# A change to a kernel

A Trainium2 kernel in raw Bass. Each change is traced through the code before it is run; then its result is given, and at the end why.

## The inputs

The reference program's inputs, by name, type and shape:

~~~text
x: float32 [8, 256, 512]
ctx_2048: float32 [8, 256, 512]
L0_xattn_ssm_kernel: float32 [32, 512]
L0_xattn_D: float32 [32]
L0_ffn_w1: float32 [2048, 512]
L0_ffn_b1: float32 [2048]
L0_ffn_w2: float32 [512, 2048]
L0_ffn_b2: float32 [512]
L1_xattn_context_lens: int32 [1]
L1_xattn_Wq: float32 [512, 512]
L1_xattn_bq: float32 [512]
L1_xattn_gq: float32 [512]
L1_xattn_Wk: float32 [512, 512]
L1_xattn_bk: float32 [512]
L1_xattn_gk: float32 [512]
L1_xattn_Wv: float32 [512, 512]
L1_xattn_bv: float32 [512]
L1_xattn_Wk_img: float32 [512, 512]
L1_xattn_bk_img: float32 [512]
L1_xattn_gk_img: float32 [512]
L1_xattn_Wv_img: float32 [512, 512]
L1_xattn_bv_img: float32 [512]
L1_xattn_Wo: float32 [512, 512]
L1_xattn_bo: float32 [512]
L1_ffn_wa: float32 [512, 16]
L1_ffn_rg: float32 [16, 512, 256]
L1_ffn_rgb: float32 [16, 256]
L1_ffn_rw1: float32 [16, 512, 256]
L1_ffn_rb1: float32 [16, 256]
L1_ffn_rw2: float32 [16, 256, 512]
L1_ffn_rb2: float32 [16, 512]
L1_ffn_sg: float32 [2, 512, 256]
L1_ffn_sgb: float32 [2, 256]
L1_ffn_sw1: float32 [2, 512, 256]
L1_ffn_sb1: float32 [2, 256]
L1_ffn_sw2: float32 [2, 256, 512]
L1_ffn_sb2: float32 [2, 512]
~~~

## The kernel

This version passes the check below. Parts that the changes do not touch are left out, as marked.

~~~python
from contextlib import ExitStack, contextmanager
import numpy as np
import concourse.bass as bass
from concourse import mybir
from concourse.alu_op_type import AluOpType as ALU
ACT = mybir.ActivationFunctionType
AX = mybir.AxisListType
F32 = mybir.dt.float32
BF16 = mybir.dt.bfloat16
I32 = mybir.dt.int32
U32 = mybir.dt.uint32
P = 128
B, S, D = 8, 256, 512
TOK = B * S
NT = TOK // P
DC = D // P
TPB = S // P
# ... lines 18 to 20 left out
H0 = S // HD0
# ... lines 22 to 29 left out
        self.engine, self.sem, self.start, self.n, self.i, self.per = engine, sem, 0, 0, None, 0
    def at(self):
        return self.start + self.n if self.i is None else self.i * self.per + (self.start + self.n)
    def __call__(self, instruction, wait=True):
# ... lines 34 to 47 left out
class Kernel:
    def __init__(self, nc, ins, out, scratch, ctx):
# ... lines 50 to 52 left out
        self.ident = sb("ident", [P, P], F32)
# ... lines 54 to 72 left out
def stage_constants(k):
    nc = k.nc
    with ExitStack() as ctx:
# ... lines 76 to 83 left out
        def _(pool):
            pool.memset(k.ident[:, :], 0.0).then_inc(zeroed, 1)
# ... lines 86 to 92 left out
            for m, base, step in ((k.ident, 0, -1), (k.ident_b, 0, -1), (k.reverse, 1 - P, 1)):
# ... lines 94 to 109 left out
def stage_ternary_weights(k):
# ... lines 111 to 113 left out
    with ExitStack() as ctx:
# ... lines 115 to 174 left out
        def _(dve):
# ... lines 176 to 181 left out
            for wi in range(2):
                dve.wait_ge(scaled, wi + 1)
                link(dve.tensor_scalar(raw[wi][:, :], raw[wi][:, :], ROUND - 1.0, ROUND + 1.0, ALU.max, ALU.min))
                dve.tensor_scalar(tern[wi][:, :], raw[wi][:, :], ROUND, None, ALU.subtract).then_inc(rounded, 1)
# ... lines 186 to 190 left out
def stage_transposes(k, ctxT, qT):
    nc = k.nc
    with ExitStack() as ctx:
        sb = lambda name, shape, dt: ctx.enter_context(nc.sbuf_tensor(name, shape, dt))
        c_in = [sb(f"c_in{i}", [P, D], F32) for i in range(4)]
        xn = [sb(f"xn{i}", [P, D], F32) for i in range(4)]
# ... lines 197 to 206 left out
        var_ready, rstd_ready, xn_ready, xn_used, dve_step = sem("t_var"), sem("t_rstd"), sem("t_xn"), sem("t_xnused"), sem("t_dve")
# ... lines 208 to 219 left out
        def _(pe):
            pe.sem_inc(c_used, 4)
            pe.sem_inc(xn_used, 4)
            with pe.Fori(0, NT // 4) as i:
                for j in range(4):
                    pe.wait_ge(c_loaded[j], i * 16 + 16)
                    pe.wait_ge(evacuated, i * 4 + (j + 1))
                    for c in range(DC):
                        last = pe.transpose(ps[j][:, c * P:(c + 1) * P], c_in[j][:, c * P:(c + 1) * P], k.ident[:, :])
# ... lines 229 to 231 left out
            with pe.Fori(0, NT // 4) as i:
                for j in range(4):
                    pe.wait_ge(xn_ready, i * 4 + (j + 1))
                    pe.wait_ge(evacuated, i * 4 + (NT + j + 1))
                    for c in range(DC):
                        last = pe.transpose(ps[j][:, c * P:(c + 1) * P], xn[j][:, (DC - 1 - c) * P:(DC - c) * P], k.ident[:, :])
# ... lines 238 to 248 left out
        def _(dve):
# ... lines 250 to 257 left out
            link(dve.tensor_tensor(diff[:, :], stats[:, :, 1], stats[:, :, 4], ALU.subtract))
# ... lines 259 to 264 left out
            with dve.Fori(0, NT // 4) as i:
                for j in range(4):
                    dve.wait_ge(transposed, i * 4 + (NT + j - 3))
                    t = bass.ds(i * 4 + j, 1)
                    dve.tensor_scalar(xn[j][:, ::-1], k.x[:, t, :], mean[:, t], rstd[:, t], ALU.subtract, ALU.mult)\
                       .then_inc(xn_ready, 1)
# ... lines 271 to 274 left out
def stage_long_conv(k, ctxT, qT, outT):
    nc = k.nc
    BP = B * PAIRS
    with ExitStack() as ctx:
# ... lines 279 to 326 left out
        def _(dve):
            dve.sem_inc(y_read, 2)
            with dve.Fori(0, H0 // 2) as i:
                for p in range(2):
# ... lines 331 to 346 left out
                    dve.tensor_reduce(o4[:, :, :, bass.ds(i * (2 * HD0) + p * HD0, HD0)], prod[p][:, :, :, :, :],
                                      AX.X, ALU.add).then_inc(reduced, 1)
def mean_var(link, dve, stats, mean, var, tmp, eps):
    link(dve.tensor_tensor(mean, stats[:, :, 1], stats[:, :, 4], ALU.add))
    link(dve.tensor_scalar(mean, mean, 0.5, None, ALU.mult))
    link(dve.tensor_tensor(tmp, stats[:, :, 1], stats[:, :, 4], ALU.subtract))
# ... lines 353 to 356 left out
def stage_ffn_entry(k, outT, mean, quant, dequant):
    nc = k.nc
    with ExitStack() as ctx:
# ... lines 360 to 365 left out
        staged, transposed, added, seen, dve_step, var_ready, r_ready = (
# ... lines 367 to 369 left out
        def _(pool):
# ... lines 371 to 374 left out
            for n, r in enumerate((r1, r2)):
                pool.wait_ge(var_ready, n + 1)
                pool.tensor_tensor(r[:, :], var[:, :], k.pow_half[:, :], ALU.pow).then_inc(r_ready, 1)
# ... lines 378 to 388 left out
        def _(dve):
            link = Link(dve, dve_step)
            dve.sem_inc(added, 4)
            with dve.Fori(0, NT // 4) as i:
                for j in range(4):
                    t = bass.ds(i * 4 + j, 1)
                    dve.wait_ge(transposed, i * 4 + (j + 5))
                    dve.tensor_tensor(k.x[:, t, :], k.x[:, t, :], ps[j][:, :].unsqueeze(1), ALU.add).then_inc(added, 1)
                    dve.wait_ge(added, i * 4 + (j + 5))
                    dve.bn_stats(stats[:, t, :], k.x[:, t, :]).then_inc(seen, 1)
                    dve.tensor_reduce(hi[:, t], k.x[:, t, :], AX.X, ALU.max).then_inc(seen, 1)
                    dve.tensor_reduce(lo[:, t], k.x[:, t, :], AX.X, ALU.min).then_inc(seen, 1)
# ... lines 401 to 403 left out
            link(dve.tensor_tensor(hi[:, :], hi[:, :], mean[:, :], ALU.subtract))
            link(dve.tensor_tensor(lo[:, :], mean[:, :], lo[:, :], ALU.subtract))
            link(dve.tensor_tensor(hi[:, :], hi[:, :], lo[:, :], ALU.max))
            dve.wait_ge(r_ready, 1)
            link(dve.tensor_scalar(tmp[:, :], var[:, :], LN_EPS, None, ALU.subtract))
# ... lines 409 to 412 left out
            dve.wait_ge(r_ready, 2)
# ... lines 414 to 420 left out
def stage_ffn(k, mean, quant, dequant):
    nc = k.nc
    with ExitStack() as ctx:
# ... lines 424 to 441 left out
        sem = lambda name: k.semaphore(("f_" + name))
# ... lines 443 to 448 left out
        qbT_psum, qbT_ready, y_psum, y_added, biased = (sem(n) for n in ("qbTp", "qbT", "yp", "ya", "biased"))
# ... lines 450 to 452 left out
        known = lambda n: isinstance(n, int)
        runs = lambda n, ahead: not known(n) or 0 <= n + ahead < NT
# ... lines 455 to 465 left out
        def _(dve):
            link = Link(dve, dve_step)
            dve.wait_ge(b_loaded, 32)
            def quantise_x(t, p):
                if not known(t) or t >= 2:
                    dve.wait_ge(qaT_psum, t - 1)
                link(dve.tensor_scalar(scaled[p][:, :], tile(t), one(mean, t), one(quant, t), ALU.subtract, ALU.mult))
                dve.tensor_scalar(qa[p][:, :], scaled[p][:, :], ROUND, ROUND, ALU.add, ALU.subtract).then_inc(qa_ready, 1)
            def add_bias1(t, p):
                dve.wait_ge(h_psum, t + 1)
                if not known(t) or t >= 2:
# ... lines 477 to 488 left out
            def scale_of(t, p):
                dve.wait_ge(centred, t + 1)
                link(dve.tensor_reduce(col(p, AMAX), h[p][:, :], AX.X, ALU.max, apply_absolute_value=True))
# ... lines 492 to 496 left out
            def round_h(t, p):
                dve.wait_ge(h_scaled, t + 1)
                dve.tensor_scalar(qb[p][:, :], h[p][:, :], ROUND, None, ALU.subtract).then_inc(qb_ready, 1)
            def add_y(t, p):
                dve.wait_ge(y_psum, t + 1)
                dve.wait_ge(biased, t + 1)
                dve.scalar_tensor_tensor(tile(t), psY[:, :].unsqueeze(1), col(p, DEQUANT), tile(t), ALU.mult, ALU.add)\
                   .then_inc(y_added, 1)
# ... lines 505 to 566 left out
        def _(pool):
            pool.memset(zeros[:, :], 0.0).then_inc(zeros_set, 1)
            pool.wait_ge(b_loaded, 32)
            def add_bias2(t, p):
                pool.wait_ge(qa_ready, t + 1)
                pool.tensor_tensor(tile(t), tile(t), b2[:, :].unsqueeze(1), ALU.add).then_inc(biased, 1)
# ... lines 573 to 585 left out
        def _(pe):
            def transpose_qa(t, p):
                pe.wait_ge(qa_ready, t + 1)
                if not known(t) or t:
# ... lines 590 to 593 left out
            def up(t, p):
                pe.wait_ge(qaT_ready, t + 1)
                if not known(t) or t:
# ... lines 597 to 602 left out
            def transpose_qb(t, p):
                pe.wait_ge(qb_ready, t + 1)
                for g in range(2):
                    if not known(t) or t:
# ... lines 607 to 610 left out
            def down(t, p):
                pe.wait_ge(qbT_ready, t * 2 + 2)
                if not known(t) or t:
                    pe.wait_ge(y_added, t)
# ... lines 615 to 617 left out
                last.then_inc(y_psum, 1)
# ... lines 619 to 639 left out
UNITS = HEADS // 2
# ... lines 641 to 645 left out
def known(n):
    return isinstance(n, int)
def three_products(pe, out, stationary, moving, first=True, last=True):
    for n, (a, b) in enumerate(((0, 0), (0, 1), (1, 0))):
        instruction = pe.matmul(out, stationary[a], moving[b], start=first and n == 0, stop=last and n == 2)
    return instruction
def stage_attention_weights(k, split, vectors, vbias, x_mean, x_rstd, sel):
    nc = k.nc
    names = ("L1_xattn_Wk_img", "L1_xattn_Wv_img", "L1_xattn_Wq", "L1_xattn_Wo")
    with ExitStack() as ctx:
# ... lines 656 to 661 left out
        sem = lambda name: k.semaphore(("w2_" + name))
# ... lines 663 to 701 left out
        def _(pe):
            pe.wait_ge(rows_loaded, 16 * 8)
            pe.transpose(ps[:, :], rows[:, :], k.ident[:, :]).then_inc(rows_turned, 1)
        @block.vector
        def _(dve):
# ... lines 707 to 712 left out
            for n in range(4):
                dve.wait_ge(high_ready, n + 1)
                dve.tensor_tensor(split[n][:, 1, :, :], raw[n % 2][:, :, :], split[n][:, 0, :, :], ALU.subtract).then_inc(low_ready, 1)
# ... lines 716 to 722 left out
def spread_on_diagonals(dve, k, diag, r):
    for t in range(TPB):
        last = dve.tensor_scalar(diag[:, t, :], k.ident[:, :], r[:, t:t + 1], None, ALU.mult)
    return last
KEY_INCS = 16 * 4
STACK_INCS = 16 * HC * 4
def stage_keys_values(k, ctxT, kw, vw, vectors, vbias, ks, v_hi, v_lo):
    nc = k.nc
    with ExitStack() as ctx:
        sb = lambda name, shape, dt: ctx.enter_context(nc.sbuf_tensor(name, shape, dt))
        c_hi = [sb(f"kv_chi{i}", [P, DC, S], BF16) for i in range(2)]
        c_lo = [sb(f"kv_clo{i}", [P, DC, S], BF16) for i in range(2)]
        u = [sb(f"kv_u{i}", [P, DC, S], F32) for i in range(2)]
        sq = sb("kv_sq", [P, DC, S], F32)
        v, r = (sb(f"kv_{n}", [P, TPB], F32) for n in ("v", "r"))
        diag = sb("kv_diag", [P, TPB, P], F32)
        kn = sb("kv_kn", [P, DC, S], F32)
        k_hi = [sb(f"kv_khi{i}", [P, DC, S], BF16) for i in range(2)]
        k_lo = [sb(f"kv_klo{i}", [P, DC, S], BF16) for i in range(2)]
        vf = [sb(f"kv_vf{i}", [P, D], F32) for i in range(2)]
        psK = [ctx.enter_context(nc.psum_tensor(f"ps_k{i}", [P, 2, S], F32)) for i in range(2)]
        psV = [ctx.enter_context(nc.psum_tensor(f"ps_v{i}", [P, D], F32)) for i in range(2)]
        psR = ctx.enter_context(nc.psum_tensor("ps_r", [P, 2, S], F32))
        sem = lambda name: k.semaphore(("k_" + name))
        c_high, c_low, k_psum, v_psum, squared, sum_psum, var_ready, r_ready, diag_ready, r_psum = (
# ... lines 748 to 751 left out
        at = lambda b: bass.ds(b * S, S)
# ... lines 753 to 756 left out
        def batches(engine, step, last=B - 1):
# ... lines 758 to 764 left out
        first = lambda b: known(b) and b == 0
        exists = lambda b: not known(b) or 0 <= b < B
        @block.gpsimd
        def _(pool):
            pool.memset(v_hi[:, :, :, HD:], 1.0)
            pool.memset(v_lo[:, :, :, HD:], 0.0)
            def step(b, p):
                pool.wait_ge(var_ready, b + 1)
                pool.tensor_tensor(r[:, :], v[:, :], k.pow_half[:, 0:TPB], ALU.pow).then_inc(r_ready, 1)
# ... lines 774 to 787 left out
        def _(act):
# ... lines 789 to 797 left out
            def squares(b, p):
                act.wait_ge(k_psum, b + 1)
                if not known(b) or b >= 2:
# ... lines 801 to 807 left out
            def products(b, p):
# ... lines 809 to 811 left out
                if not known(b) or b + 2 < B:
# ... lines 813 to 822 left out
        def _(dve):
            def split_context(b, p):
                dve.wait_ge(c_high, b + 1)
                dve.tensor_tensor(c_lo[p][:, :, :], ctxT[:, :, at(b)], c_hi[p][:, :, :], ALU.subtract).then_inc(c_low, 1)
# ... lines 827 to 831 left out
            def products(b, p):
                for t in range(2):
                    dve.wait_ge(v_psum, b * 2 + (t + 1))
                    if not known(b) or b:
                        dve.wait_ge(v_high, b * 2 + (t - 1))
                    dve.tensor_tensor(vf[t][:, :], psV[t][:, :], vbias[:, :], ALU.add).then_inc(v_full, 1)
                for t in range(2):
                    dve.wait_ge(v_high, b * 2 + (t + 1))
                    dve.tensor_tensor(vtile(v_lo, b, t), heads(vf[t][:, :]), vtile(v_hi, b, t), ALU.subtract)
                if not known(b) or b + 2 < B:
# ... lines 842 to 844 left out
                dve.wait_ge(r_ready, b + 1)
                spread_on_diagonals(dve, k, diag, r).then_inc(diag_ready, 1)
            def normalise(b, p):
                if not known(b) or b:
# ... lines 849 to 854 left out
                dve.tensor_tensor(k_lo[p][:, :, :], kn[:, :, :], k_hi[p][:, :, :], ALU.subtract).then_inc(k_low, 1)
# ... lines 856 to 859 left out
        def _(pe):
            def keys(b, p):
# ... lines 862 to 864 left out
                for f in range(DC):
                    for c in range(DC):
                        last = three_products(pe, psK[f // 2][:, f % 2, :],
# ... lines 868 to 870 left out
            def spread(b):
                pe.wait_ge(diag_ready, b + 1)
                pe.matmul(psR[:, 1, :], k.ones[:, :], diag[:, :, :].rearrange("p t q -> p (t q)"), start=True, stop=True)\
                  .then_inc(r_psum, 1)
            def values(b, p, t):
                if not first(b):
                    pe.wait_ge(v_full, b * 2 + (t - 1))
                for c in range(DC):
                    last = three_products(pe, psV[t][:, :], [a[p][:, c, t * P:(t + 1) * P] for a in (c_hi, c_lo)],
# ... lines 880 to 896 left out
def stage_attention(k, ks, v_hi, v_lo, qw, ow, vectors, x_mean, x_rstd, sel):
    nc = k.nc
    with ExitStack() as ctx:
# ... lines 900 to 902 left out
        xn = two("at_xn", [P, D], F32)
        x_hi, x_lo = sb("at_xhi", [P, DC, S], BF16), sb("at_xlo", [P, DC, S], BF16)
        qn, sq = sb("at_qn", [P, DC, S], F32), sb("at_sq", [P, DC, S], F32)
        v, r = (sb(f"at_{n}", [P, TPB], F32) for n in ("v", "r"))
        diag = sb("at_diag", [P, TPB, P], F32)
        q_hi, q_lo = sb("at_qhi", [P, DC, S], BF16), sb("at_qlo", [P, DC, S], BF16)
        qs = two("at_qs", [P, HC, DC, S], BF16)
        kb = two("at_kb", [P, HC, DC, S], BF16)
        negmax = two("at_negmax", [P, 4], F32)
        maxes = sb("at_maxes", [P, 2, P], BF16)
        maxT = sb("at_maxT", [P, 2, P], BF16)
        pf = two("at_pf", [P, 2, 2, S], F32)
        ph, pl = ([sb(f"at_{n}{i}", [P, 2, 2, S], BF16) for i in range(4)] for n in ("ph", "pl"))
        rden = sb("at_rden", [P, 4], F32)
        o = two("at_o", [P, 2, D], F32)
        o_hi, o_lo = sb("at_ohi", [P, DC, S], BF16), sb("at_olo", [P, DC, S], BF16)
        psS = ctx.enter_context(nc.psum_tensor("ps_s", [P, 2, 2, S], F32))
        psT = ctx.enter_context(nc.psum_tensor("ps_st", [P, 2, 2, S], F32))
        psM = ctx.enter_context(nc.psum_tensor("ps_m", [P, 2, P], BF16))
        psO = ctx.enter_context(nc.psum_tensor("ps_o", [P, 4, VC], F32))
        psP = [ctx.enter_context(nc.psum_tensor(f"ps_p{i}", [P, D], F32)) for i in range(2)]
        sem = lambda name: k.semaphore(("at_" + name))
        b_loaded, dve_step, maxes_zeroed = (sem(n) for n in ("bl", "dve", "mz"))
        s_psum, max_read, maxes_ready, m_psum, maxT_ready, st_psum, exped, p_high, p_low, o_psum, o_read = (
            sem(n) for n in ("sp", "mr", "mx", "mp", "mt", "stp", "ex", "ph", "pl", "op", "od"))
        xn_ready, biased, xt_psum, x_high, x_low, q_psum, squared, normed, q_high, q_low = (
            sem(n) for n in ("xn", "bi", "xtp", "xh", "xl", "qp", "sq", "no", "qh", "ql"))
        sum_psum, var_ready, r_ready, diag_ready, r_psum = (sem(n) for n in ("sup", "var", "rr", "di", "rp"))
        ot_psum, ot_high, ot_low, y_psum, y_added = (sem(n) for n in ("otp", "oth", "otl", "yp", "ya"))
# ... lines 932 to 934 left out
        xtile = lambda t: k.x[:, bass.ds(t, 1), :]
        one = lambda a, t: a[:, bass.ds(t, 1)]
        in_q = lambda b, ahead: not known(b) or 0 <= b + ahead < B
        in_g = lambda b, u, off: not known(b) or 0 <= b * UNITS + u + off < B * UNITS
# ... lines 939 to 941 left out
        def steps(engine, step, link=None, per=0):
# ... lines 943 to 951 left out
                    step(b, b % 2, u)
        @block.sync
        def _(sp):
            sp.dma_start(bo[:, :], broadcast_rows(k.ins["L1_xattn_bo"], D)).then_inc(b_loaded, 16)
            def step(b, p, u):
                if u == 2 and in_q(b, 1):
                    if not known(b) or b >= 1:
                        sp.wait_ge(st_psum, b * G)
                    sp.dma_start(kb[1 - p][:, :, :, :], ks[bass.ds(b + 1, 1), :, :, :, :].rearrange("o p h c s -> (o p) h c s"))\
                      .then_inc(k_loaded[1 - p], 16)
                if u == 3 and in_q(b, 1):
                    for j, part in enumerate((q_hi, q_hi, q_lo, q_lo)):
                        if j % 2 == 0:
                            sp.wait_ge((q_high, q_low)[j // 2], b + 2)
                        for h in range(HC):
                            sp.dma_start(qs[1 - p][j * HD:(j + 1) * HD, h, :, :], part[h * HD:(h + 1) * HD, :, :])\
                              .then_inc(stacked[1 - p], 16)
            steps(sp, step)
        @block.gpsimd
        def _(pool):
            pool.memset(maxes[:, :, :], 0.0).then_inc(maxes_zeroed, 1)
            pool.wait_ge(b_loaded, 16)
            def step(b, p, u):
                if u == 5 and in_q(b, 2):
                    for t in range(2):
                        pool.wait_ge(xn_ready, b * 2 + (4 + t + 1))
                        pool.tensor_tensor(xtile(b * 2 + (4 + t)), xtile(b * 2 + (4 + t)), bo[:, :].unsqueeze(1), ALU.add)\
                            .then_inc(biased, 1)
                if in_g(b, u, 0):
                    g = b * G + u
                    pool.wait_ge(p_high, g + 1)
                    pool.tensor_tensor(pl[u % 4][:, :, :, :], pf[u % 2][:, :, :, :], ph[u % 4][:, :, :, :], ALU.subtract)\
                        .then_inc(p_low, 1)
                if u == 0 and in_q(b, 1):
                    pool.wait_ge(var_ready, b + 2)
                    pool.tensor_tensor(r[:, :], v[:, :], k.pow_half[:, 0:TPB], ALU.pow).then_inc(r_ready, 1)
            steps(pool, step)
        @block.scalar
        def _(act):
            def biased_and_squared(q, c):
                act.wait_ge(q_psum, q * DC + (c + 1))
                if c == 0 and (not known(q) or q):
                    act.wait_ge(normed, q * DC)
                bias = vectors[:, ROWS["bq"] + c:ROWS["bq"] + c + 1]
                act.activation(qn[:, c, :], psP[1 - c % 2][:, 0:S], ACT.Identity, bias=bias).then_inc(squared, 1)
                act.activation(sq[:, c, :], psP[1 - c % 2][:, 0:S], ACT.Square, bias=bias).then_inc(squared, 1)
            def step(b, p, u):
                if u == 0 and in_q(b, 1):
                    biased_and_squared(b + 1, 2)
                    biased_and_squared(b + 1, 3)
                if u == 2 and in_q(b, 1):
                    act.wait_ge(normed, b * DC + 2 * DC)
                    if not known(b) or b + 1 >= 1:
                        act.wait_ge(stacked[p], stack_count(b, p))
                    act.activation(q_hi[:, :, :], qn[:, :, :], ACT.Copy).then_inc(q_high, 1)
                if u == 3 and in_q(b, -1):
                    for t in range(2):
                        act.wait_ge(ot_psum, b * 2 + (t - 1))
                        act.activation(o_hi[:, :, t * P:(t + 1) * P], psP[1 - t][:, :].rearrange("p (c t) -> p c t", c=DC),
                                       ACT.Copy).then_inc(ot_high, 1)
                if u == 6 and in_q(b, 2):
                    for t in range(2):
                        act.wait_ge(xt_psum, b * 2 + (4 + t + 1))
                        act.activation(x_hi[:, :, t * P:(t + 1) * P], psP[1 - t][:, :].rearrange("p (c t) -> p c t", c=DC),
                                       ACT.Copy).then_inc(x_high, 1)
                if u == 7 and in_q(b, 2):
                    biased_and_squared(b + 2, 0)
                    biased_and_squared(b + 2, 1)
                if in_g(b, u, 0):
                    g = b * G + u
                    act.wait_ge(st_psum, g + 1)
                    if not known(b) or g >= 2:
                        act.wait_ge(p_low, g - 1)
                    act.activation(pf[u % 2][:, :, :, :], psT[:, :, :, :], ACT.Exp, scale=SCORE_SCALE).then_inc(exped, 1)
                    act.wait_ge(exped, g + 1)
                    act.activation(ph[u % 4][:, :, :, :], pf[u % 2][:, :, :, :], ACT.Copy).then_inc(p_high, 1)
            steps(act, step)
        @block.vector
        def _(dve):
            link = Link(dve, dve_step)
# ... lines 1032 to 1049 stand in the diff
                if u == 3 and in_q(b, -1):
                    for t in range(2):
                        dve.wait_ge(ot_high, b * 2 + (t - 1))
                        half = slice(t * P, (t + 1) * P)
                        dve.tensor_tensor(o_lo[:, :, half], psP[1 - t][:, :].rearrange("p (c t) -> p c t", c=DC),
                                          o_hi[:, :, half], ALU.subtract).then_inc(ot_low, 1)
                if u == 6 and in_q(b, 2):
                    for t in range(2):
                        dve.wait_ge(x_high, b * 2 + (4 + t + 1))
# ... lines 1059 to 1067 stand in the diff
                    po = p if u >= 2 else 1 - p
                    link(dve.reciprocal(rden[:, :], psO[:, :, HD]))
                    dst = o[po][:, :, uo * 2 * HD:(uo + 1) * 2 * HD].rearrange("p q (j d) -> p j q d", j=2)
                    dve.tensor_tensor(dst, psO[:, :, 0:HD].rearrange("p (j q) d -> p j q d", j=2),
                                      rden[:, :].rearrange("p (j q) -> p j q", j=2).unsqueeze(3).broadcast_to([P, 2, 2, HD]),
                                      ALU.mult).then_inc(o_read, 1)
                if u == 0 and in_q(b, 1):
                    dve.wait_ge(sum_psum, b + 2)
                    dve.tensor_scalar(v[:, :], psP[0][:, 0:TPB], 1.0 / D, RMS_EPS, ALU.mult, ALU.add).then_inc(var_ready, 1)
                if u == 1 and in_q(b, 1):
                    dve.wait_ge(r_psum, b + 2)
# ... lines 1079 to 1090 stand in the diff
                        if not known(b) or b + 2 >= 1:
                            dve.wait_ge(xt_psum, tile - 1)
                        dve.tensor_scalar(xn[t][:, :], xtile(tile), one(x_mean, tile), one(x_rstd, tile),
                                          ALU.subtract, ALU.mult).then_inc(xn_ready, 1)
            steps(dve, step, link, 2 * (8 * 2))
        @block.tensor
        def _(pe):
            def scores(b, p, u, g):
                if u == 0:
                    pe.wait_ge(stacked[p], stack_count(b, p))
                    pe.wait_ge(k_loaded[p], b * 8 + 8 * (2 - p))
                if not known(g) or g:
                    pe.wait_ge(max_read, g)
                c, h0 = u // 2, 2 * (u % 2)
                for j in range(2):
                    for q in range(2):
                        last = pe.matmul(psS[:, j, q, :], qs[p][:, h0 + j, c, q * P:(q + 1) * P], kb[p][:, h0 + j, c, :],
                                         start=True, stop=True)
                last.then_inc(s_psum, 1)
            def turn_maxes(g):
                pe.wait_ge(maxes_ready, g + 1)
                if not known(g) or g:
                    pe.wait_ge(maxT_ready, g)
                for q in range(2):
                    last = pe.transpose(psM[:, q, :], maxes[:, q, :], k.ident_b[:, :])
                last.then_inc(m_psum, 1)
            def values(b, u, g):
                pe.wait_ge(p_low, g + 1)
                if not known(g) or g:
                    pe.wait_ge(o_read, g)
                for j in range(2):
                    for q in range(2):
                        cols = slice(q * P, (q + 1) * P)
                        for n, (pr, vv) in enumerate(((ph, v_hi), (ph, v_lo), (pl, v_hi))):
                            for kc in range(2):
                                last = pe.matmul(psO[:, 2 * j + q, :], pr[u % 4][:, j, kc, cols],
                                                 vv[:, bass.ds(b * 2 + kc, 1), 2 * u + j, :].rearrange("p o d -> p (o d)"),
                                                 start=(n == 0 and kc == 0), stop=(n == 2 and kc == 1))
                last.then_inc(o_psum, 1)
            def transposed_scores(b, p, u, g):
                pe.wait_ge(maxT_ready, g + 1)
                if not known(g) or g:
                    pe.wait_ge(exped, g)
                c, h0 = u // 2, 2 * (u % 2)
                for j in range(2):
                    for kc in range(2):
                        pe.matmul(psT[:, j, kc, :], kb[p][:, h0 + j, c, kc * P:(kc + 1) * P], qs[p][:, h0 + j, c, :],
                                  start=True, stop=False)
                        last = pe.matmul(psT[:, j, kc, :], sel[:, j, :], maxT[:, :, :].rearrange("p q t -> p (q t)"),
                                         start=False, stop=True)
# ... lines 1141 to 1152 stand in the diff
                if in_g(b, u, 0):
                    transposed_scores(b, p, u, g)
                if in_g(b, u, 2):
                    nb, np_, nu = (b, p, u + 2) if u + 2 < UNITS else (b + 1, 1 - p, u + 2 - UNITS)
# ... lines 1157 to 1162 stand in the diff
                if u == 0 and in_q(b, 1):
                    pe.wait_ge(squared, b * (2 * DC) + 4 * DC)
                    square_sums(pe, k, psP[0], sq).then_inc(sum_psum, 1)
                if u == 1 and in_q(b, 1):
                    pe.wait_ge(diag_ready, b + 2)
                    pe.matmul(psP[0][:, S:], k.ones[:, :], diag[:, :, :].rearrange("p t q -> p (t q)"), start=True, stop=True)\
                      .then_inc(r_psum, 1)
                if u == 2 and in_q(b, -1):
                    pe.wait_ge(o_read, b * G)
                    if in_q(b, 1):
                        pe.wait_ge(normed, b * DC + 2 * DC)
                    for t in range(2):
                        for c in range(DC):
                            last = pe.transpose(psP[1 - t][:, c * P:(c + 1) * P], o[1 - p][:, t, c * P:(c + 1) * P], k.ident[:, :])
# ... lines 1177 to 1195 stand in the diff
                if u == 7 and in_q(b, 2):
                    queries(b + 2, 2)
                    queries(b + 2, 3)
            steps(pe, step)
E_N = 16
SH_N = 2
FE = 256
F2 = FE // P
BLK = 256
ST = BLK // P
NBLK = (2 * TOK + E_N * (BLK - 1)) // BLK
FLOOR = 0.498
def stage_router(k, xf, xT_hi, xT_lo, xaff, sgu, sd):
    nc = k.nc
    with ExitStack() as ctx:
        sb = lambda name, shape, dt: ctx.enter_context(nc.sbuf_tensor(name, shape, dt))
        two = lambda name, shape, dt: [sb(f"{name}{i}", shape, dt) for i in range(2)]
        wa = sb("r_wa", [P, DC, E_N], F32)
        stats = sb("r_stats", [P, NT, 6], F32)
        mean, var, tmp, rstd = (sb(f"r_{n}", [P, NT], F32) for n in ("mean", "var", "tmp", "rstd"))
        xn, xT = two("r_xn", [P, D], F32), two("r_xT", [P, DC, P], F32)
        ex = sb("r_exp", [P, NT, E_N], F32)
        psX = [ctx.enter_context(nc.psum_tensor(f"ps_rx{i}", [P, D], F32)) for i in range(2)]
        psL = ctx.enter_context(nc.psum_tensor("ps_rl", [P, NT * E_N], F32))
        raw = [sb(f"r_raw{i}", [P, 1024], F32) for i in range(6)]
        w_loaded, w_high = [k.semaphore(f"r_w{i}") for i in range(6)], k.semaphore("r_whi")
        dst = [(sgu, e, m) for e in range(SH_N) for m in range(2)] + [(sd, e, 0) for e in range(SH_N)]
        place = lambda n, s: (dst[n][0][:, s, dst[n][1], dst[n][2], :] if n < 4 else dst[n][0][:, s, dst[n][1], :])
        sem = lambda name: k.semaphore(("r_" + name))
        wa_loaded, stat_done, dve_step, var_ready, rstd_ready, xn_ready, added, x_psum, xT_ready, x_high, x_low, logits, exped = (
            sem(n) for n in ("wa", "stat", "dve", "var", "rstd", "xn", "add", "xp", "xT", "xh", "xl", "log", "ex"))
        block = ctx.enter_context(nc.Block())
        row = lambda a, t: a[:, bass.ds(t, 1), :]
        cols = lambda a, t: a[:, :, bass.ds(t * P, P)]
        chunks = lambda a: a.rearrange("p (c t) -> p c t", c=DC)
        @block.sync
        def _(sp):
            sp.dma_start(wa[:, :, :], k.ins["L1_ffn_wa"].rearrange("(c p) e -> p c e", p=P)).then_inc(wa_loaded, 16)
            for n in range(6):
                src = k.ins[("L1_ffn_sg", "L1_ffn_sw1")[dst[n][2]] if n < 4 else "L1_ffn_sw2"][dst[n][1], :, :]
                sp.dma_start(raw[n][:, :].rearrange("p (c n) -> p c n", c=D // P if n < 4 else F2),
                             src.rearrange("(c p) n -> p c n", p=P)).then_inc(w_loaded[n], 16)
        @block.gpsimd
        def _(pool):
            pool.wait_ge(var_ready, 1)
            pool.tensor_tensor(rstd[:, :], var[:, :], k.pow_half[:, :], ALU.pow).then_inc(rstd_ready, 1)
            with pool.Fori(0, NT // 2) as i:
                for p in range(2):
                    t = i * 2 + p
                    pool.wait_ge(xn_ready, i * 4 + (2 * p + 2))
                    pool.tensor_tensor(row(k.x, t), row(k.x, t), xn[p][:, :].unsqueeze(1), ALU.add).then_inc(added, 1)
        @block.vector
        def _(dve):
            link = Link(dve, dve_step)
            for t in range(NT):
                dve.bn_stats(stats[:, t, :], k.x[:, t, :]).then_inc(stat_done, 1)
            dve.wait_ge(stat_done, NT)
            mean_var(link, dve, stats, mean[:, :], var[:, :], tmp[:, :], LN_EPS)
            dve.sem_inc(var_ready, 1)
            dve.wait_ge(rstd_ready, 1)
            def normalise(t, p):
                if not known(t) or t >= 2:
                    dve.wait_ge(added, t - 1)
                    dve.wait_ge(x_psum, t - 1)
                scale = (mean[:, bass.ds(t, 1)], rstd[:, bass.ds(t, 1)], ALU.subtract, ALU.mult)
                dve.tensor_scalar(xn[p][:, :], row(k.x, t), *scale).then_inc(xn_ready, 1)
                dve.tensor_scalar(row(xf, t), row(k.x, t), *scale).then_inc(xn_ready, 1)
            def split(t, p):
                dve.wait_ge(x_high, t + 1)
                dve.tensor_tensor(cols(xT_lo, t), xT[p][:, :, :], cols(xT_hi, t), ALU.subtract).then_inc(x_low, 1)
            normalise(0, 0)
            normalise(1, 1)
            with dve.Fori(0, NT // 2 - 1) as i:
                for p in range(2):
                    normalise(i * 2 + (p + 2), p)
                    split(i * 2 + p, p)
            for t in range(NT - 2, NT):
                split(t, t % 2)
            dve.wait_ge(exped, 1)
            link(dve.tensor_scalar(ex[:, :, :], ex[:, :, :], 1.0, None, ALU.add))
            dve.reciprocal(xaff[:, :, :], ex[:, :, :])
            for n in range(6):
                dve.wait_ge(w_high, n + 1)
                dve.tensor_tensor(place(n, 1), raw[n][:, :], place(n, 0), ALU.subtract)
        @block.tensor
        def _(pe):
            def turn(t, p):
                pe.wait_ge(xn_ready, t * 2 + 1)
                if not known(t) or t >= 2:
                    pe.wait_ge(xT_ready, t - 1)
                for c in range(DC):
                    last = pe.transpose(psX[p][:, c * P:(c + 1) * P], xn[p][:, c * P:(c + 1) * P], k.ident[:, :])
# ... lines 1288 to 1304 left out
        def _(act):
            act.sem_inc(logits, 2)
            act.sem_inc(x_low, 2)
            with act.Fori(0, NT // 2) as i:
                for p in range(2):
# ... lines 1310 to 1312 left out
                    act.wait_ge(x_low, i * 2 + (p + 1))
                    act.activation(xT[p][:, :, :], chunks(psX[p][:, :]), ACT.Copy).then_inc(xT_ready, 1)
                    act.wait_ge(xT_ready, t + 1)
                    act.activation(cols(xT_hi, t), xT[p][:, :, :], ACT.Copy).then_inc(x_high, 1)
# ... lines 1317 to 1321 left out
def stage_route_and_shared(k, xf, xT_hi, xT_lo, xaff, sgu, sd, slots, share, combine, wrow):
    nc = k.nc
    with ExitStack() as ctx:
# ... lines 1325 to 1333 left out
        both = sb("s_both", [P, NT, E_N], F32)
        before = sb("s_before", [P, P], F32)
# ... lines 1336 to 1349 left out
        sem = lambda name: k.semaphore(("s_" + name))
# ... lines 1351 to 1369 left out
        def _(dve):
# ... lines 1371 to 1379 left out
            for s in range(2):
                link(dve.tensor_tensor(hot[s][:, :, :], iota_e[:, :].unsqueeze(1).broadcast_to([P, NT, E_N]),
# ... lines 1382 to 1385 left out
            for s in range(2):
                link(dve.tensor_tensor(share[:, s, :], best[:, :, s], total[:, :], ALU.mult))
                link(dve.tensor_tensor(le[:, 0:NT, :] if s else combine[:, :, :], hot[s][:, :, :],
                                       share[:, s, :].unsqueeze(2).broadcast_to([P, NT, E_N]), ALU.mult))
# ... lines 1390 to 1399 left out
            link(dve.tensor_scalar(blocks[0][:, :], blocks[0][:, :], ROUND, ROUND, ALU.add, ALU.subtract))
# ... lines 1401 to 1406 left out
            link(dve.tensor_tensor(start[:, :], blocks[b][:, :], start[:, :], ALU.subtract))
            link(dve.tensor_tensor(pos[:, :, :], psR[:, 0, :].rearrange("p (t e) -> p t e", e=E_N), run[a][:, 0:NT, :], ALU.add))
            link(dve.tensor_scalar(blocks[b][:, :], start[:, :], float(BLK), None, ALU.mult))
            link(dve.tensor_tensor(pos[:, :, :], pos[:, :, :], blocks[b][:, :].unsqueeze(1).broadcast_to([P, NT, E_N]), ALU.add))
            for s in range(2):
                link(dve.tensor_tensor(both[:, :, :], pos[:, :, :], hot[s][:, :, :], ALU.mult))
                link(dve.tensor_reduce(slotf[:, s, :], both[:, :, :], AX.X, ALU.add))
            dve.tensor_copy(slots[:, :, :], slotf[:, :, :]).then_inc(slots_ready, 1)
            link(dve.tensor_tensor(le[:, :, :], start[:, :].unsqueeze(1).broadcast_to([P, NBLK, E_N]),
                                   iota_j[:, :].unsqueeze(2).broadcast_to([P, NBLK, E_N]), ALU.is_le))
            link(dve.tensor_reduce(wf[:, :], le[:, :, :], AX.X, ALU.add))
# ... lines 1418 to 1421 left out
            with dve.Fori(0, CH) as i:
                for e in range(SH_N):
# ... lines 1424 to 1430 left out
                    dve.tensor_tensor(y_lo[0][:, e, :, :], yf[e][:, :, :], y_hi[0][:, e, :, :], ALU.subtract).then_inc(y_low, 1)
                for s in range(ST):
                    dve.wait_ge(d_psum, i * ST + (s + 2))
                    x = k.x[:, bass.ds(i * ST + s, 1), :]
                    dve.tensor_tensor(x, x, psD[s][:, :].unsqueeze(1), ALU.add).then_inc(d_added, 1)
# ... lines 1436 to 1450 left out
        def _(pe):
# ... lines 1452 to 1458 left out
            def up(i, e):
                for ps, m in ((psG, 0), (psU, 1)):
                    for f in range(F2):
                        for c in range(DC):
                            col = c * FE + f * P
                            last = three_products(pe, ps[e][:, f, :], [sgu[:, s, e, m, col:col + P] for s in range(2)],
                                                  [a[:, c, bass.ds(i * BLK, BLK)] for a in (xT_hi, xT_lo)], c == 0, c == DC - 1)
                last.then_inc(gu_psum, 1)
            def down(i):
                for e in range(SH_N):
                    pe.wait_ge(y_low, i * SH_N + (e + 1 + SH_N))
                for s in range(ST):
                    pe.wait_ge(d_added, i * ST + (s + 1))
                    for e in range(SH_N):
                        for f in range(F2):
                            last = three_products(pe, psD[s][:, :], [a[0][:, e, f, s * P:(s + 1) * P] for a in (y_hi, y_lo)],
# ... lines 1475 to 1485 left out
def stage_experts(k, wrow):
    nc = k.nc
    with ExitStack() as ctx:
# ... lines 1489 to 1494 left out
        x_hi, x_lo = two("e_xhi", [P, DC, BLK], BF16), two("e_xlo", [P, DC, BLK], BF16)
# ... lines 1496 to 1502 left out
        sem = lambda name: k.semaphore(("e_" + name))
        up_loaded, down_loaded, biases_loaded, rows_loaded, stored = (
            [sem(f"{n}{i}") for i in range(2)] for n in ("ul", "dl", "bl", "rl", "st"))
        up_high, up_low, down_high, down_low, x_psum, x_high, x_low, gu_psum, gelu_done, y_full, y_high, y_low = (
# ... lines 1507 to 1525 left out
        exists = lambda j: not known(j) or 0 <= j < NBLK
        first = lambda j: known(j) and j < 2
# ... lines 1528 to 1580 left out
        def _(act):
# ... lines 1582 to 1589 left out
            def x_split(j, p):
                for s in range(ST):
# ... lines 1592 to 1594 left out
                    act.activation(x_hi[p][:, :, s * P:(s + 1) * P], psX[s][:, :].rearrange("p (c t) -> p c t", c=DC),
                                   ACT.Copy).then_inc(x_high, 1)
# ... lines 1597 to 1625 left out
        def _(dve):
# ... lines 1627 to 1641 left out
            def x_split(j, p):
                for s in range(ST):
                    dve.wait_ge(x_high, j * ST + (s + 1))
                    part = slice(s * P, (s + 1) * P)
                    dve.tensor_tensor(x_lo[p][:, :, part], psX[s][:, :].rearrange("p (c t) -> p c t", c=DC),
                                      x_hi[p][:, :, part], ALU.subtract).then_inc(x_low, 1)
            def y_split(j, p):
                dve.wait_ge(y_high, j + 1)
                dve.tensor_tensor(y_lo[p][:, :, :], yf[p][:, :, :], y_hi[p][:, :, :], ALU.subtract).then_inc(y_low, 1)
            def up_weights(j, p):
                for m in range(2):
                    dve.wait_ge(up_high, j * 2 + (m + 1))
                    dve.tensor_tensor(up_split(lo[m][p]), up_weight(raw[m][p]), up_split(hi[m][p]), ALU.subtract)\
                       .then_inc(up_low, 1)
            def down_weights(j, p):
                dve.wait_ge(down_high, j + 1)
                dve.tensor_tensor(lo[2][p][:, :], raw[2][p][:, :], hi[2][p][:, :], ALU.subtract).then_inc(down_low, 1)
# ... lines 1659 to 1673 left out
        def _(pe):
            def turn(j, p):
                pe.wait_ge(rows_loaded[p], half(j, p, 16) + 16)
                if not known(j) or j:
                    pe.wait_ge(x_low, j * ST)
                for s in range(ST):
                    for c in range(DC):
                        last = pe.transpose(psX[s][:, c * P:(c + 1) * P], rows[p][:, s, c::DC], k.ident[:, :])
                    last.then_inc(x_psum, 1)
            def up(j, p):
                pe.wait_ge(x_low, j * ST + ST)
                if not first(j):
                    pe.wait_ge(y_full, j - 1)
                for m, ps in ((0, psG), (1, psU)):
                    pe.wait_ge(up_low, j * 2 + (m + 1))
                    for f in range(F2):
                        for c in range(DC):
                            col = (c * F2 + f) * P
                            last = three_products(pe, ps[p][:, f, :], [a[m][p][:, col:col + P] for a in (hi, lo)],
                                                  [a[p][:, c, :] for a in (x_hi, x_lo)], c == 0, c == DC - 1)
                last.then_inc(gu_psum, 1)
            def down(j, p):
                pe.wait_ge(y_low, j + 1)
                pe.wait_ge(down_low, j + 1)
                if not known(j) or j:
                    pe.wait_ge(out_ready, j)
                for s in range(ST):
                    for f in range(F2):
                        last = three_products(pe, psD[s][:, :], [a[p][:, f, s * P:(s + 1) * P] for a in (y_hi, y_lo)],
# ... lines 1703 to 1712 left out
def stage_combine(k, slots, share, combine, out):
    nc = k.nc
    with ExitStack() as ctx:
# ... lines 1716 to 1724 left out
        sem = lambda name: k.semaphore(("m_" + name))
# ... lines 1726 to 1757 left out
        def _(pe):
            for i in range(4):
                for j in range(4):
                    last = pe.transpose(psC[i][:, j, :], combine[:, 4 * i + j, :], k.ident[:, :])
                last.then_inc(turned, 1)
            pe.wait_ge(b_low, 1)
            for t in range(NT):
# ... lines 1765 to 1767 left out
                three_products(pe, psB[t % 2][:, :], [a[:, t, :] for a in (mixT_hi, mixT_lo)], [b2_hi[:, :], b2_lo[:, :]])\
                    .then_inc(b_psum, 1)
        @block.vector
        def _(dve):
# ... lines 1772 to 1774 left out
            dve.tensor_tensor(b2_lo[:, :], b2[:, :], b2_hi[:, :], ALU.subtract).then_inc(b_low, 1)
            for i in range(4):
                dve.wait_ge(mix_high, i + 1)
                dve.tensor_tensor(mixT_lo[0:E_N, 4 * i:4 * i + 4, :], psC[i][:, :, :], mixT_hi[0:E_N, 4 * i:4 * i + 4, :],
                                  ALU.subtract).then_inc(mix_low, 1)
# ... lines 1780 to 1788 left out
def build(nc, ins, out, scratch):
    with ExitStack() as ctx:
        k = Kernel(nc, ins, out, scratch, ctx)
        left = lambda stack, name, shape, dt: stack.enter_context(nc.sbuf_tensor(name, shape, dt))
        stage_constants(k)
        with ExitStack() as attention:
            with ExitStack() as context:
# ... lines 1796 to 1813 left out
                qw, ow = (left(attention, n, [P, 2, DC, D], BF16) for n in ("qw", "ow"))
                x_mean, x_rstd = (left(attention, n, [P, NT], F32) for n in ("x_mean", "x_rstd"))
                sel = left(attention, "sel", [P, 2, P], BF16)
                with ExitStack() as kv:
                    kw, vw = (left(kv, n, [P, 2, DC, D], BF16) for n in ("kw", "vw"))
                    vbias = left(kv, "vbias", [P, D], F32)
                    stage_attention_weights(k, (kw, vw, qw, ow), k.vectors, vbias, x_mean, x_rstd, sel)
                    stage_keys_values(k, ctxT, kw, vw, k.vectors, vbias, ks, v_hi, v_lo)
            stage_attention(k, ks, v_hi, v_lo, qw, ow, k.vectors, x_mean, x_rstd, sel)
# ... lines 1823 to 1837 left out
def program(nc, ins, out):
    scratch = {"taps": nc.dram_tensor("taps_padded", [H0, PAD + D], F32, kind="Internal").ap(),
               "keys": nc.dram_tensor("keys_stacked", [B, P, HC, DC, S], BF16, kind="Internal").ap(),
# ... lines 1841 to 1848 left out
def kernel(**inputs):
# ... lines 1850 to 1857 left out
    out = nc.dram_tensor("out", (B, S, D), F32, kind="ExternalOutput").ap()
    program(nc, ins, out)
    return _run(nc, [arrays], core_ids=[0]).results[0]["out"]
~~~

## The check

Each version is built for the chip and then run in the instruction-level simulator with its race detector on. The run must end, and the outputs must be finite and agree with the reference within bounds. A version can fail by a data race, a semaphore race, a deadlock, NaN or inf, wrong values, a read of memory that it has not written, or a refusal by the build. The simulator fills memory that was never written with NaN and refuses most reads of bytes that still belong to an earlier tile.

## Change 1, to the kernel above

~~~diff
--- before.py
+++ after.py
@@ -1032,18 +1032,18 @@
             dve.wait_ge(maxes_zeroed, 1)
             def step(b, p, u):
                 g = b * G + u
+                if u == 1 and in_q(b, 1):
+                    dve.wait_ge(r_ready, b + 2)
+                    spread_on_diagonals(dve, k, diag, r).then_inc(diag_ready, 1)
+                for t in range(2):
+                    if u == 4 + t and in_q(b, -1):
+                        tile = b * 2 + (t - 2)
+                        dve.wait_ge(y_psum, b * 2 + (t - 1))
+                        dve.wait_ge(biased, b * 2 + (t - 1))
+                        dve.tensor_tensor(xtile(tile), xtile(tile), psP[1 - t][:, :].unsqueeze(1), ALU.add).then_inc(y_added, 1)
                 if in_g(b, u, 1):
                     dve.wait_ge(m_psum, g + 2)
                     dve.tensor_copy(maxT[:, :, :], psM[:, :, :]).then_inc(maxT_ready, 1)
-                if in_g(b, u, 2):
-                    n = u % 2
-                    dve.wait_ge(s_psum, g + 3)
-                    dve.tensor_reduce(negmax[n][:, :].rearrange("p (j q) -> p j q", j=2), psS[:, :, :, :], AX.X, ALU.max,
-                                      negate=True).then_inc(max_read, 1)
-                    dve.wait_ge(max_read, g + 3)
-                    m = negmax[n][:, :].rearrange("p (j q) -> p q j", j=2)
-                    link(dve.tensor_copy(maxes[:, :, 0:4:2], m))
-                    dve.tensor_tensor(maxes[:, :, 1:4:2], m, maxes[:, :, 0:4:2], ALU.subtract).then_inc(maxes_ready, 1)
                 if u == 2 and in_q(b, 1):
                     dve.wait_ge(q_high, b + 2)
                     dve.tensor_tensor(q_lo[:, :, :], qn[:, :, :], q_hi[:, :, :], ALU.subtract).then_inc(q_low, 1)
@@ -1059,9 +1059,15 @@
                         half = slice(t * P, (t + 1) * P)
                         dve.tensor_tensor(x_lo[:, :, half], psP[1 - t][:, :].rearrange("p (c t) -> p c t", c=DC),
                                           x_hi[:, :, half], ALU.subtract).then_inc(x_low, 1)
-                if u == 1 and in_q(b, 1):
-                    dve.wait_ge(r_ready, b + 2)
-                    spread_on_diagonals(dve, k, diag, r).then_inc(diag_ready, 1)
+                if in_g(b, u, 2):
+                    n = u % 2
+                    dve.wait_ge(s_psum, g + 3)
+                    dve.tensor_reduce(negmax[n][:, :].rearrange("p (j q) -> p j q", j=2), psS[:, :, :, :], AX.X, ALU.max,
+                                      negate=True).then_inc(max_read, 1)
+                    dve.wait_ge(max_read, g + 3)
+                    m = negmax[n][:, :].rearrange("p (j q) -> p q j", j=2)
+                    link(dve.tensor_copy(maxes[:, :, 0:4:2], m))
+                    dve.tensor_tensor(maxes[:, :, 1:4:2], m, maxes[:, :, 0:4:2], ALU.subtract).then_inc(maxes_ready, 1)
                 if in_g(b, u, -2):
                     dve.wait_ge(o_psum, g - 1)
                     uo = (u - 2) % UNITS
@@ -1079,12 +1085,6 @@
                     for c in range(DC):
                         dve.scalar_tensor_tensor(qn[:, c, :], qn[:, c, :], vectors[:, ROWS["gq"] + c:ROWS["gq"] + c + 1],
                                                  psP[0][:, S:], ALU.mult, ALU.mult).then_inc(normed, 1)
-                for t in range(2):
-                    if u == 4 + t and in_q(b, -1):
-                        tile = b * 2 + (t - 2)
-                        dve.wait_ge(y_psum, b * 2 + (t - 1))
-                        dve.wait_ge(biased, b * 2 + (t - 1))
-                        dve.tensor_tensor(xtile(tile), xtile(tile), psP[1 - t][:, :].unsqueeze(1), ALU.add).then_inc(y_added, 1)
                 if u == 4 and in_q(b, 2):
                     for t in range(2):
                         tile = b * 2 + (4 + t)
@@ -1141,12 +1141,17 @@
                 last.then_inc(st_psum, 1)
             def queries(q, c):
                 if c == 0:
-                    pe.wait_ge(x_low, q * 2 + 2)
+                    pe.wait_ge(x_high, q * 2 + 2)
                 if c >= 2:
                     pe.wait_ge(squared, q * (2 * DC) + 2 * (c - 1))
+                cols = slice(c * P, (c + 1) * P)
                 for kc in range(DC):
-                    last = three_products(pe, psP[1 - c % 2][:, 0:S], [qw[:, s, kc, c * P:(c + 1) * P] for s in range(2)],
-                                          [x_hi[:, kc, :], x_lo[:, kc, :]], kc == 0, kc == DC - 1)
+                    pe.matmul(psP[1 - c % 2][:, 0:S], qw[:, 0, kc, cols], x_hi[:, kc, :], start=(kc == 0), stop=False)
+                    pe.matmul(psP[1 - c % 2][:, 0:S], qw[:, 1, kc, cols], x_hi[:, kc, :], start=False, stop=False)
+                if c == 0:
+                    pe.wait_ge(x_low, q * 2 + 2)
+                for kc in range(DC):
+                    last = pe.matmul(psP[1 - c % 2][:, 0:S], qw[:, 0, kc, cols], x_lo[:, kc, :], start=False, stop=(kc == DC - 1))
                 last.then_inc(q_psum, 1)
             def step(b, p, u):
                 g = b * G + u
@@ -1157,6 +1162,14 @@
                     scores(nb, np_, nu, g + 2)
                 if in_g(b, u, 1):
                     turn_maxes(g + 1)
+                if u == 5 and in_q(b, 2):
+                    for t in range(2):
+                        pe.wait_ge(xn_ready, b * 2 + (4 + t + 1))
+                        if not known(b) or b >= 1:
+                            pe.wait_ge(y_added, b * 2 + (t - 1))
+                        for c in range(DC):
+                            last = pe.transpose(psP[1 - t][:, c * P:(c + 1) * P], xn[t][:, c * P:(c + 1) * P], k.ident[:, :])
+                        last.then_inc(xt_psum, 1)
                 if in_g(b, u, -2):
                     ob, ou = (b, u - 2) if u >= 2 else (b - 1, u + UNITS - 2)
                     values(ob, ou, g - 2)
@@ -1177,19 +1190,11 @@
                         last.then_inc(ot_psum, 1)
                 for t in range(2):
                     if u == 3 + t and in_q(b, -1):
-                        pe.wait_ge(ot_low, b * 2)
+                        pe.wait_ge(ot_low, b * 2 + (t - 1))
                         for c in range(DC):
                             last = three_products(pe, psP[1 - t][:, :], [a[:, c, t * P:(t + 1) * P] for a in (o_hi, o_lo)],
                                                   [ow[:, s, c, :] for s in range(2)], c == 0, c == DC - 1)
                         last.then_inc(y_psum, 1)
-                if u == 5 and in_q(b, 2):
-                    for t in range(2):
-                        pe.wait_ge(xn_ready, b * 2 + (4 + t + 1))
-                        if not known(b) or b >= 1:
-                            pe.wait_ge(y_added, b * 2 + (t - 1))
-                        for c in range(DC):
-                            last = pe.transpose(psP[1 - t][:, c * P:(c + 1) * P], xn[t][:, c * P:(c + 1) * P], k.ident[:, :])
-                        last.then_inc(xt_psum, 1)
                 if u == 6 and in_q(b, 2):
                     queries(b + 2, 0)
                     queries(b + 2, 1)
~~~

### Trace

1. The hunks, in order.
 - DVE step, head: `spread_on_diagonals` (diag, r, r_ready, diag_ready) and the y add (psP, y_psum, biased, y_added) move to the front.
 - DVE step, middle: the maxes block (psS, negmax, maxes, max_read, maxes_ready) moves behind q_lo, o_lo and x_lo.
 - PE `queries`: the c==0 entry wait becomes `x_high, q*2+2`. The x_hi products run first, then `x_low, q*2+2`, then the x_lo products. Bank: `psP[1 - c % 2]`.
 - PE step: the xn transposes at u==5 move ahead of `values`.
 - PE y products: the `ot_low` wait goes from b*2 to b*2+(t-1).

2. Can the early diag block stall DVE at u=1? r_ready b+2 comes from Pool at u=0, after var_ready b+2, which DVE gives at u=0. Pool first needs p_high g+1 from ACT, which needs st_psum of PE step 0. That needs maxT_ready g+1, given one DVE step earlier. Nothing there needs DVE step 1. The previous diag reader is covered by DVE's earlier r_psum wait.

3. Can the y add lead to a cycle? At u=4 it waits for y_psum b*2-1, incremented at the end of PE step 3. At u=5 it waits for b*2, from PE step 4. Both are earlier steps. PE at u=5 waits for y_added b*2 before `values`. That add now precedes DVE's `o_psum` wait of step 5, so the chain is PE4, DVE5 head, PE5 transposes, PE5 values, DVE5 o_read. It is acyclic. The transposes also need xn_ready b*2+5 and +6 from DVE u=4, again earlier.

4. Does the moved maxes block lose an order? Writing maxes for g+2 needs turn_maxes(g+1) finished. `dve.wait_ge(m_psum, g + 2)` still stands ahead of it. `scores(g+2)` waits for max_read g+2 and `turn_maxes(g+1)` for maxes_ready g+2, both from DVE step g-1. The two link calls keep their order (maxes, then reciprocal), so 32 per loop trip holds.

5. DVE now waits at u=2 for q_high, at u=3 for ot_high and at u=6 for x_high before doing its maxes. ACT u=3 needs ot_psum from PE step 2, which needs o_read b*G (DVE u=1) and normed (DVE u=1). ACT u=6 needs xt_psum from PE step 5. None needs the delayed maxes of the same step, so no deadlock forms.

6. The finer `ot_low`: for t=0 the count b*2-1 means o_lo's first half for batch b-1 is done. Its source was `psP[1]`, and y for t=0 writes `psP[1]`, whose ACT reader finished before DVE's ot_high wait passed. The second half's readers use `psP[0]`, another bank. For t=1 the value is b*2, as before.

7. `queries` operands: x_hi, x_lo and qw are BF16 in SBUF, output [P,256] F32 in one bank. start is set only at kc==0 on the first product, stop only on the last x_lo product. The sum holds the same three products per kc.

8. Which accesses did the old x_low wait order besides x_lo's bytes? ACT reads `psP[1 - t]` for x_hi, and DVE's x_lo block also reads `psP[1 - t][:, :]`: t=0 from psP[1], t=1 from psP[0]. `queries(b+2, 0)` writes `psP[1][:, 0:S]`, the bank of the t=0 subtract.

9. First trip, b=-2, u=6: ACT raises x_high to 1, then 2, without waiting for DVE. DVE after x_high>=1 reads psP[1]; after x_high>=2 it reads psP[0]. PE passes x_high>=2 and starts the kc=0 product into psP[1] with start=True. x_low>=2 is waited for only after eight matmuls. Nothing makes DVE's psP[1] read finish first.

10. Could another PE wait in a middle trip close this? Before queries at u=6 PE waits for maxT_ready g+1, max_read g+2, maxes_ready g+2 and o_read g-2, all from DVE step 5 or earlier; p_low and exped come from Pool and ACT, and stacked and k_loaded from DMAs that SP issues at its steps u=3 and u=2. None follows x_lo of step 6. Per the Trainium skill's PSUM page, a TensorE write and a VectorE read of one bank and quadrant must be semaphore-guarded, and an overlap is a collision. For c=1, the x_low wait inside c=0 has already passed, so psP[0] is safe.

11. Ranking: the scheduling moves and the ot_low count close. The unordered pair on psP[1], the x_lo subtract against the first query matmul, appears from the first query group on and recurs for all eight batches. Damaged x_lo values would only be a consequence. The forecast is a data race reported by the detector.

Verdict before the run: it fails with a data race (chance of passing: 4 in 100).

### Result

The version failed with a data race.

~~~text
PsumBankConflict: PSUM bank conflict (core 0): PE WRITE(ps_p1) and the earlier DVE READ(ps_p1) both use PSUM bank 7, partitions 0-31, and nothing orders them: the earlier instruction is DVE instruction #1110 and engine PE is only synchronized with DVE instructions through #1109.
Prior Instruction I-4495 : DVE TensorTensor wait:S[at_xh]>=1 out=[dt.bfloat16@at_xlo_set:[[1024, 128], [256, 4], [1, 128]]] in=[dt.float32@ps_p1_set:[[512, 128], [1, 512]], dt.bfloat16@at_xhi_set:[[1024, 128], [256, 4], [1, 128]]] op=AluOpType.subtract  update:S[at_xl]++1
Current Instruction I-5490 :  PE Matmult wait:S[at_xh]>=2 out=[dt.float32@ps_p1_set:[[512, 128], [1, 256]]] in=[dt.bfloat16@at_xhi_set:[[1024, 128], [1, 256]], dt.bfloat16@qw_set:[[4096, 128], [1, 128]]] start_tensor_calc=True stop_tensor_calc=False tile_size=(128, 128) tile_position=(0, 0) 
~~~

## Trying a fix

Steps 8 to 10 found it: PE's matmul I-5490, past `at_xh` >= 2, writes `ps_p1` beside DVE's subtract I-4495, #1110; PE knows DVE only through #1109. A wait for `x_low` at `q * 2 + 1` supplies the missing order and leaves the second half's subtract overlapping.

~~~diff
--- before.py
+++ after.py
@@ -1143,4 +1143,5 @@
                 if c == 0:
                     pe.wait_ge(x_high, q * 2 + 2)
+                    pe.wait_ge(x_low, q * 2 + 1)
                 if c >= 2:
                     pe.wait_ge(squared, q * (2 * DC) + 2 * (c - 1))
~~~

The first subtract raises `x_low` to `q * 2 + 1` once its read of `psP[1]` is over; the second reads `psP[0]`, written only after the full wait. `x_high` still covers both halves of `x_hi`. The uncounted increment follows the counted one on DVE, so the count is safe. DVE's step 6 needs only PE work placed before `queries`, so no cycle forms. The remaining risk is a fault in the other moves that this race hid. Chance of passing: 92 in 100.

The patched version passed the check.

The run confirms that the added wait, together with the moves that were kept, passes this check; the patched version was not run on a chip. The patch cures the race and adds no more order than the bank needs. It gives up one overlap: the first x_hi products no longer run beside the t=0 subtract, though they may still run beside the t=1 subtract. No hunk was tested alone, and the printed lines show no other place to mend.

## Why change 1 failed

A wait on a semaphore orders the instructions that raised it and whatever is already ordered before them. ACT raises `x_high` before DVE's reads, which themselves wait for it, so its count says nothing of whether those reads are over. In the passing kernel, `x_low, q * 2 + 2` stood before the first product and covered DVE's reads of both psP banks as well as x_lo's bytes.

A chip would be harmed too if the two overlap: the Trainium skill's PSUM page says a TensorE write with a VectorE read on one bank and quadrant raises `PSUM_COLLISION` and can return wrong data. The chip case was not run.

The trace in hindsight. The forecast before the failing run was right, by the real cause. Steps 8 and 9 decided it, and they hold. Their counts hold too: at b=-2, q is 0, `x_high` must reach 2, and four kc trips of two matmuls make eight. The patched version keeps the DVE reordering, the earlier transposes and the finer `ot_low` count, so its pass agrees with what steps 2 to 6 found of them, taken together under this check.

To carry over. When a wait is moved later or replaced by one on another engine's semaphore, list every access the old wait ordered, including the producer's reads of the PSUM bank about to be overwritten, not only the buffer the semaphore is named for.
